# A change to a kernel

A Trainium2 kernel in raw Bass. Each change is traced through the code before it is run; then its result is given, and at the end why.

## The inputs

From the reference program:

~~~python
kernel_name = 'mk_flamingo_gated_d2_seqx_r8_3fe86b'
~~~

The reference program's inputs, by name, type and shape:

~~~text
x: float32 [16, 128, 256]
ctx_2048: float32 [16, 128, 256]
itok_BxS_0_1023: int32 [16, 128]
g_xattn: float32 [2]
g_ffn: float32 [2]
L0_xattn_ssm_kernel: float32 [16, 256]
L0_xattn_D: float32 [16]
L0_ffn_Wr: float32 [16, 256]
L0_ffn_bias: float32 [16]
L0_ffn_Wg: float32 [16, 256, 128]
L0_ffn_Wu: float32 [16, 256, 128]
L0_ffn_Wd: float32 [16, 128, 256]
L0_ffn_sWg: float32 [256, 128]
L0_ffn_sWu: float32 [256, 128]
L0_ffn_sWd: float32 [128, 256]
L1_xattn_W_kvc: float32 [256, 64]
L1_xattn_W_dq: float32 [256, 96]
L1_xattn_W_uq: float32 [96, 2048]
L1_xattn_W_qr: float32 [96, 1024]
L1_xattn_W_uk: float32 [64, 2048]
L1_xattn_W_kr: float32 [64, 64]
L1_xattn_W_uv: float32 [64, 2048]
L1_xattn_W_o: float32 [2048, 256]
L1_ffn_w1: float32 [682, 256]
L1_ffn_w3: float32 [682, 256]
L1_ffn_w2: float32 [256, 682]
~~~

## The kernel

This version passes the check below. Parts that the changes do not touch are left out, as marked.

~~~python
import concourse.bass as bass
from concourse import mybir
from contextlib import ExitStack
B, S, D = 16, 128, 256
NT = 16
DK = D // 128
E, I = 16, 128
NH0, HD0 = 16, 8
NB = 47
H, HD, KVC, QC, R = 16, 128, 64, 96, 64
HID = 682
NC = (HID + 127) // 128
# ... lines 13 to 17 left out
NEG = -1e30
LOOKBACK = 8
# ... lines 20 to 23 left out
C_ID, C_COS, C_SIN, C_K4 = 0, 128, 256, 384
C_TRI, C_THR, C_IOTA, C_BLK, C_UP = 512, 768, 784, 800, 800 + NB
C_J = C_UP + 128
C_B = C_J + HD0
C_P = C_B + B
NCF = C_P + 1
def flamingo_kernel(nc, x, ctxd, segT, gates, ssm, ssmD, WrT, rbias, Wg, Wu, Wd, sWg, sWu, sWd,
# ... lines 31 to 38 left out
    with ctx:
        def sb(name, shape, dt=f32):
            return ctx.enter_context(nc.sbuf_tensor(name, shape, dt))
        def sem(name):
            return ctx.enter_context(nc.semaphore(name))
        cf = sb("cf", [128, NCF])
        cb = sb("cb", [128, 256], bf16)
        ident, cosT, sinT = cf[:, C_ID:C_ID + 128], cf[:, C_COS:C_COS + 128], cf[:, C_SIN:C_SIN + 128]
        identb, trib = cb[:, 0:128], cb[:, 128:256]
        onesb = sb("onesb", [128, 128], bf16)
        onesf = sb("onesf", [128, 128])
        X = sb("X", [128, NT, D])
        XN = sb("XN", [128, NT, D])
        CT = sb("CT", [128, DK, NT, 128])
        QT = sb("QT", [128, DK, NT, 128])
# ... lines 54 to 58 left out
        Wr = sb("Wr", [128, DK, E])
# ... lines 60 to 64 left out
        R2 = sb("R2", [128, 1536])
        CW = sb("CW", [128, H // 2, D])
# ... lines 67 to 75 left out
        zk = sb("zk", [NH0, 384])
        dsb = sb("dsb", [NH0, 1])
        small = sb("small", [128, 64])
        small2 = sb("small2", [128, 128])
        wc = sb("wc", [128, 2, NT])
# ... lines 81 to 83 left out
        eid = sb("eid", [128, NB], i32)
        segi = sb("segi", [128, B], i32)
        segf = sb("segf", [128, B])
        AR = sb("AR", [128, 15872])
        def ar(lo, n):
            return AR[:, lo:lo + n]
        T = ar(0, 4096).rearrange("p (h l) -> p h l", h=NH0)
        kv = ar(8192, 2 * DK * NPAIR * B).rearrange("p (u k n) -> p u k n", u=2, k=DK)
        o = 8192 + 2 * DK * NPAIR * B
        prod = ar(o, 2 * DK * 64 * B).rearrange("p (u k n) -> p u k n", u=2, k=DK)
        K01 = ar(0, 2048).rearrange("p (b s) -> p b s", b=B)
        K10 = ar(2048, 2048).rearrange("p (b s) -> p b s", b=B)
        KVr = ar(4096, 1024).rearrange("p (b c) -> p b c", b=B)
        maskb = ar(5120, 1024).bitcast(bf16).rearrange("p (b k) -> p b k", b=B)
        RT = ar(6144, 2048)
        SG = 8192
        uqT = ar(SG, H * QC).rearrange("p (h c) -> p h c", h=H)
        ukT = ar(SG + 1536, H * KVC).rearrange("p (h c) -> p h c", h=H)
        uvT = ar(SG + 2560, H * KVC).rearrange("p (h c) -> p h c", h=H)
        wo = ar(SG + 3584, H * D).rearrange("p (h d) -> p h d", h=H)
        XNf = XN[:, :, :].rearrange("p t d -> p (t d)")
# ... lines 105 to 107 left out
        hh = XNf[:, 1792:2048].rearrange("p (u d) -> p u d", u=2)
        hT = XNf[:, 2048:2304].rearrange("p (u d) -> p u d", u=2)
        yb = XNf[:, 2304:3328].rearrange("p (u d) -> p u d", u=4)
# ... lines 111 to 119 stand in the diff
        Q = WE[:, 0:2048].rearrange("p (u h n) -> p u h n", u=2, h=2)
        P = WE[:, 2048:4096].rearrange("p (u i k) -> p u i k", u=2, i=8)
        PT = WE[:, 4096:6144].rearrange("p (u i k) -> p u i k", u=2, i=8)
        ra = WE[:, 6144:7168].rearrange("p (u n) -> p u n", u=2)
        rbm = WE[:, 7168:8192].rearrange("p (u n) -> p u n", u=2)
        CTf = CT[:, :, :, :].rearrange("p k t n -> p (k t n)")
        QTf = QT[:, :, :, :].rearrange("p k t n -> p (k t n)")
# ... lines 127 to 130 left out
        w1f = ar(SG, DK * HID).rearrange("p (k n) -> p k n", k=DK)
        w3f = ar(SG + DK * HID, DK * HID).rearrange("p (k n) -> p k n", k=DK)
        w2f = ar(SG + 2 * DK * HID, NC * D).rearrange("p (c d) -> p c d", c=NC)
        o = SG + 2 * DK * HID + NC * D
        w1q = ar(o, HID).bitcast(bf16).rearrange("p (k n) -> p k n", k=DK)
        w3q = ar(o + HID, HID).bitcast(bf16).rearrange("p (k n) -> p k n", k=DK)
        w2q = ar(o + 2 * HID, NC * D // 2).bitcast(bf16).rearrange("p (c d) -> p c d", c=NC)
# ... lines 138 to 146 left out
        wtmp = RT[:, 0:1536]
        rs = R2[:, 0:16].rearrange("p (u i) -> p u i", u=2)
        nm = R2[:, 16:32].rearrange("p (u i) -> p u i", u=2)
        mx = R2[:, 32:48].rearrange("p (u i) -> p u i", u=2)
        ri = R2[:, 48:64].rearrange("p (u i) -> p u i", u=2)
        PSt = ctx.enter_context(nc.psum_tensor("PS", [128, 8, 512], f32))
        def bank(k, n=1):
            return PSt[:, k, :] if n == 1 else PSt[:, k:k + n, :]
        Xn = nc.dram_tensor("Xn", [NT * 128, D], f32, kind="Internal").ap()
        YG = nc.dram_tensor("YG", [NB * 128, D], f32, kind="Internal").ap()
        Z = nc.dram_tensor("Z", [NH0, 384], f32, kind="Internal").ap()
# ... lines 158 to 167 left out
        s.x2 = sem("x2")
        s.x3 = sem("x3")
        s.yg0 = sem("yg0")
# ... lines 171 to 179 stand in the diff
        s.seg = sem("seg")
        s.xn2 = sem("xn2")
        s.xn_out = sem("xn_out")
        s.out_ready = sem("out_ready")
        s.sh_res = sem("sh_res")
# ... lines 185 to 187 left out
        s.qr_w = sem("qr_w")
        s.res2 = sem("res2")
        s.w_ffn = sem("w_ffn")
# ... lines 191 to 198 stand in the diff
        s.x_xp = sem("x_xp")
# ... lines 200 to 207 stand in the diff
        s.sh_silu = sem("sh_silu")
        s.xg_xp = sem("xg_xp")
        s.gu_ready = sem("gu_ready")
# ... lines 211 to 242 left out
        s.dn_ready = sem("dn_ready")
        s.g_hi = sem("g_hi")
        s.kv_ready = sem("kv_ready")
# ... lines 246 to 260 stand in the diff
        s.slots = sem("slots")
        s.slotsB = sem("slotsB")
        s.h_T = sem("h_T")
# ... lines 264 to 276 left out
        s.mask = sem("mask")
        s.kr_sb = sem("kr_sb")
        s.scale_sb = sem("scale_sb")
        s.scale_r = sem("scale_r")
        s.ternary = sem("ternary")
# ... lines 282 to 287 stand in the diff
        s.d_stats = sem("d_stats")
        s.rstd4 = sem("rstd4")
        s.rope_mul = sem("rope_mul")
# ... lines 291 to 298 stand in the diff
        ctx_in = [s.ctx0, s.ctx1, s.ctx2, s.ctx3]
        x_in = [s.x0, s.x1, s.x2, s.x3]
        yg_out = [s.yg0, s.yg1, s.yg2, s.yg3]
        block = ctx.enter_context(nc.Block())
        @block.sync
# ... lines 304 to 320 stand in the diff
                             (sWgu[:, :, 1, :], sWu.rearrange("(k p) c -> p k c", p=128)),
                             (sWdn[:, :], sWd)):
                sp.dma_start(dst, src).then_inc(s.shared_w, 16)
            for k in range(DK):
                for c, w in ((0, Wg), (1, Wu)):
                    sp.dma_start(WGU[:, k, :, c * I:(c + 1) * I],
                                 w.rearrange("e (k p) c -> k p e c", p=128)[k]).then_inc(s.moe_w, 16)
            sp.dma_start(WD, Wd.rearrange("e p d -> p e d")).then_inc(s.moe_w, 16)
            for a in range(2):
                sp.dma_start(Wk2[:, :, a, :], Wkvc.rearrange("(k p) c -> p k c", p=128)).then_inc(s.ab_w, 16)
                sp.dma_start(Wkr2[:, a, :], Wkr).then_inc(s.ab_w, 16)
            sp.dma_start(Wdqs[:, :, :], Wdq.rearrange("(k p) c -> p k c", p=128)).then_inc(s.ab_w, 16)
            sp.dma_start(segi[:, :], segT).then_inc(s.seg, 16)
            for t in range(NT):
                sp.wait_ge(s.xn2, t + 1)
                sp.dma_start(Xn[t * 128:(t + 1) * 128, :], XN[:, t, :]).then_inc(s.xn_out, 16)
            sp.wait_ge(s.out_ready, NT)
            for dst, src in ((uqT, WuqT), (ukT, WukT), (uvT, WuvT), (wo, Wo)):
                sp.dma_start(dst, src.rearrange("(h p) c -> p h c", p=128)).then_inc(s.ab_w, 16)
            for c in range(4):
                sp.wait_ge(s.sh_res, c + 1)
                for j in range(HD0):
                    dst = Xm.rearrange("b (h j) d -> j b h d", j=HD0)[j]
                    sp.dma_start(dst[:, 4 * c:4 * c + 4, :], X[j * B:(j + 1) * B, 4 * c:4 * c + 4, :]).then_inc(s.xm_out, 16)
            sp.wait_ge(s.xm_out, 4 * HD0 * 16)
            sp.dma_start(X[:, :, :], Xm.rearrange("b s d -> s b d")).then_inc(s.xin, 16)
            sp.wait_ge(s.y_blk, NB)
            sp.dma_start(WRA, Wqr).then_inc(s.qr_w, 16)
            sp.wait_ge(s.res2, B)
            sp.dma_start(w1f, w1T.rearrange("(k p) n -> p k n", p=128)).then_inc(s.w_ffn, 16)
            sp.dma_start(w3f, w3T.rearrange("(k p) n -> p k n", p=128)).then_inc(s.w_ffn, 16)
            sp.wait_ge(s.w_abs, 1)
            sp.dma_start(w2f[:, 0:NC - 1, :], w2T[0:(NC - 1) * 128, :].rearrange("(c p) d -> p c d", p=128)).then_inc(s.w_ffn, 16)
            sp.dma_start(w2f[0:HID - (NC - 1) * 128, NC - 1, :], w2T[(NC - 1) * 128:HID, :]).then_inc(s.w_ffn, 16)
            for b in range(B):
                sp.wait_ge(s.yout, b + 1)
                sp.dma_start(out[b], X[:, b, :]).then_inc(s.out_dma, 16)
# ... lines 358 to 368 stand in the diff
                                     scale=rstd[:, t:t + 1]).then_inc(signal, 1)
            for c in range(5):
                if c < 4:
# ... lines 372 to 374 left out
                if c >= 1:
                    for u in (2 * c - 2, 2 * c - 1):
                        act.wait_ge(s.x_xp, u + 1)
                        nc.scalar.activation(QT[:, :, 2 * u:2 * u + 2, :].rearrange("p k t n -> p t k n"),
                                             bank(6 + u % 2).rearrange("p (t k n) -> p t k n", t=2, k=DK), ACT.Copy).then_inc(s.x_T, 1)
            act.wait_ge(s.small, 16)
            nc.scalar.activation(tg[:, :], gt[:, :], ACT.Tanh).then_inc(s.tg_ready, 1)
# ... lines 382 to 391 stand in the diff
            for g in range(4):
                act.wait_ge(s.sh_up, g + 1)
                nc.scalar.activation(shs[:, g, :], bank(2 * (g % 2)), ACT.Silu).then_inc(s.sh_silu, 1)
            for n in range(NB + 4):
                if n < NB:
# ... lines 397 to 399 left out
                    nc.scalar.activation(xgT[:, n % 2, :, :], bank(n % 2)[:, 0:256].rearrange("p (k t) -> p k t", k=DK),
                                         ACT.Copy).then_inc(s.xg_T, 1)
                m = n - 1
                if 0 <= m < NB:
# ... lines 404 to 411 left out
            def latent(g, c):
                if c < 2:
                    act.wait_ge(s.xn3_xp, 2 * g + c + 1)
                    nc.scalar.activation(xbT[:, :, c * 256:(c + 1) * 256], bank(4).rearrange("p (k n) -> p k n", k=DK),
                                         ACT.Copy).then_inc(s.xn3_T, 1)
                else:
                    act.wait_ge(s.qc_ready, g + 1)
                    nc.scalar.activation(qc[g % 2], bank(4)[0:QC, :], ACT.Copy).then_inc(s.qc_sb, 1)
            def q_nope(u):
# ... lines 421 to 423 left out
                nc.scalar.activation(Q[0:64, u % 2, 0, :], bank(2)[0:64, :], ACT.Copy)
                nc.scalar.activation(Q[64:128, u % 2, 1, :], bank(2)[64:128, :], ACT.Copy).then_inc(s.q_n, 1)
# ... lines 426 to 434 left out
            for c in range(2):
                act.wait_ge(s.ab_ready, c + 1)
                nc.scalar.activation(WN[:, 4 * c:4 * c + 4, :, :], bank(4 + c)[0:QC, :].rearrange("p (m a c) -> p m a c", a=2, c=KVC),
                                     ACT.Copy).then_inc(s.ab_sb, 1)
            for c in range(4):
                act.wait_ge(s.cw_ready, c + 1)
                nc.scalar.activation(CW[:, 2 * c:2 * c + 2, :], bank(6 + c % 2).rearrange("p (m d) -> p m d", m=2),
                                     ACT.Copy).then_inc(s.cw_sb, 1)
            for c in range(2):
                act.wait_ge(s.kt_ready, c + 1)
                nc.scalar.activation(KVr[:, 8 * c:8 * c + 8, :], bank(6 + c).rearrange("p (b c) -> p b c", b=8), ACT.Copy).then_inc(s.kt_sb, 1)
            def split_rows(g, t):
# ... lines 447 to 449 left out
                nc.scalar.activation(xp[g % 2][0][:, :, t * 256:(t + 1) * 256],
                                     bank(t if g else 4).rearrange("p (k n) -> p k n", k=DK), ACT.Copy).then_inc(s.split_hi, 1)
# ... lines 452 to 455 left out
            for u in range(33):
                g, m = u // 8, u % 8
                if u >= 1:
# ... lines 459 to 461 left out
                    nc.scalar.activation(PT[:, (u - 1) % 2, 0:4, :], bank(5).rearrange("p (i q) -> p i q", i=4), ACT.Copy).then_inc(s.pt_a, 1)
# ... lines 463 to 472 left out
                if u >= 1:
# ... lines 474 to 476 left out
                    nc.scalar.activation(OT[(u - 1) // 8 % 2][:, (u - 1) % 8, :, :], bank(7).rearrange("p (b q) -> p b q", b=4),
                                         ACT.Copy).then_inc(s.ot_ready, 1)
# ... lines 479 to 488 left out
            for n in range(4 * NC):
# ... lines 490 to 499 left out
                nc.scalar.activation(gs[g % 2][0][0:m, c, :], gg[0:m, n % 2, :], ACT.Copy).then_inc(s.g_hi, 1)
                if c in (1, 2) and g < 3:
                    split_rows(g + 1, c - 1)
        @block.tensor
# ... lines 504 to 510 stand in the diff
                    pe.wait_ge(s.x_T, u - 1)
                for t in range(2):
                    for k in range(DK):
                        ins = tr(bank(6 + u % 2)[:, (2 * t + k) * 128:(2 * t + k + 1) * 128],
                                 XN[:, 2 * u + t, k * 128:(k + 1) * 128], ident)
                ins.then_inc(s.x_xp, 1)
            def conv(h):
                pe.wait_ge(s.kv_ready, h + 1)
                if h % 4 == 0:
                    pe.wait_ge(toep[h // 4], 16)
                if h >= 2:
                    pe.wait_ge(s.prod_raw, h - 1)
                p = 3 * (h % 2)
                for lo, dst, n0, n in ((0, bank(p)[:, 0:PA * B], 0, PA * B), (0, bank(p + 2)[:, 0:PB * B], PA * B, PB * B),
                                       (1, bank(p + 1)[:, 0:PA * B], 0, PA * B),
                                       (1, bank(p + 2)[:, PB * B:2 * PB * B], PA * B, PB * B)):
                    for k in range(lo + 1):
                        ins = mm(dst, T[:, h, (lo - k) * 128:(lo - k + 1) * 128], kv[:, h % 2, k, n0:n0 + n],
                                 start=(k == 0), stop=(k == lo))
                ins.then_inc(s.y_ready, 1)
            def token_sum(t):
                pe.wait_ge(s.prod_ready, t + 1)
# ... lines 533 to 573 stand in the diff
                    for k in range(DK):
# ... lines 575 to 601 stand in the diff
                ins = mm(bank(6)[:, v * B:(v + 1) * B], SP4[:, v, :], cf[:, C_B:C_B + B], start=True, stop=True)
            ins.then_inc(s.spread_ps, 1)
# ... lines 604 to 606 left out
            pe.wait_ge(s.sh_res, 4)
            experts = {}
            for n in range(NB + 3):
                if n < NB:
# ... lines 611 to 613 left out
                    for k in range(DK):
                        ins = tr(bank(n % 2)[:, k * 128:(k + 1) * 128], xg[:, n % 4, k * 128:(k + 1) * 128], ident)
                    ins.then_inc(s.xg_xp, 1)
                m = n - 1
                if 0 <= m < NB:
                    e = pe.value_load(eid[0:1, m:m + 1], min_val=0, max_val=E - 1)
# ... lines 620 to 623 left out
                    for k in range(DK):
                        ins = mm(bank(2 + m % 2)[:, 0:2 * I], xgT[:, m % 2, k, :], WGU[:, k, bass.ds(e, 1), :].rearrange("p e c -> p (e c)"),
# ... lines 626 to 628 left out
                if 0 <= m < NB:
# ... lines 630 to 632 left out
                    tr(bank(4 + m % 2)[:, 0:I], hh[:, m % 2, :], ident).then_inc(s.h_xp, 1)
# ... lines 634 to 661 left out
            def project(u):
# ... lines 663 to 667 left out
                mm(bank(2), WN[:, m, :, :].rearrange("p a c -> p (a c)"), qc[g % 2], start=True, stop=True).then_inc(s.proj_n, 1)
                if u:
                    pe.wait_ge(s.rope_read, u)
                mm(bank(3), WRA[:, m, :, :].rearrange("p a c -> p (a c)"), qc[g % 2], start=True, stop=True).then_inc(s.proj, 1)
# ... lines 672 to 709 left out
            pe.wait_ge(s.y_sb, NB)
# ... lines 711 to 723 left out
            for c in range(4):
                if c >= 2:
                    pe.wait_ge(s.cw_sb, c - 1)
                for i in range(4):
                    h = 4 * c + i
                    lo = 64 * (h % 2)
# ... lines 730 to 777 left out
            pe.wait_ge(s.mask, 2)
# ... lines 779 to 783 left out
            for u in range(33):
# ... lines 785 to 811 left out
                if u == FFN_SCALE:
                    pe.wait_ge(s.abs_sum, 3)
                    pe.wait_ge(s.res3, u - 8)
                    mm(bank(4)[:, 0:3], onesf[:, :], small[:, 32:35], start=True, stop=True).then_inc(s.scale_r, 1)
# ... lines 816 to 844 left out
        def _(pool):
# ... lines 846 to 851 left out
            def rsqrt(lo, n, wait, value, signal, shifted=False):
                pool.wait_ge(wait, value)
                nc.gpsimd.tensor_scalar(rstd[:, lo:lo + n], mv[:, lo:lo + n, 1], LN_EPS, None, ALU.add).then_inc(s.pool, 1)
                done[0] += 1
                pool.wait_ge(s.pool, done[0])
                ins = tt(rstd[:, lo:lo + n], rstd[:, lo:lo + n], mhalf[:, lo:lo + n], ALU.pow)
                if not shifted:
                    ins.then_inc(signal, 1)
                    return
                ins.then_inc(s.pool, 1)
                nc.gpsimd.tensor_scalar(shift[:, lo:lo + n], mv[:, lo:lo + n, 0], -1.0, None, ALU.mult).then_inc(s.pool, 1)
                done[0] += 2
                pool.wait_ge(s.pool, done[0])
                tt(shift[:, lo:lo + n], shift[:, lo:lo + n], rstd[:, lo:lo + n], ALU.mult).then_inc(signal, n)
            def products(h):
                pool.wait_ge(ctx_in[h // 4], 16)
                if h >= 2:
                    pool.wait_ge(s.y_ready, h - 1)
                for i in range(HD0):
                    n = i + 1
                    c = CT[:, :, h, :]
                    ins = tt(kv[:, h % 2, :, pair(i) * B:(pair(i) + n) * B].rearrange("p k (j b) -> p k j b", b=B),
                             c[:, :, 0:n * B].rearrange("p k (j b) -> p k j b", b=B),
                             c[:, :, i * B:(i + 1) * B].unsqueeze(2).to_broadcast([128, DK, n, B]), ALU.mult)
                ins.then_inc(s.kv_ready, 1)
            rsqrt(0, 4, s.ln1_stats, 1, s.rstd1, True)
            products(0)
            rsqrt(4, 4, s.ln1_stats, 2, s.rstd1, True)
            products(1)
            for c in (2, 3):
                rsqrt(4 * c, 4, s.ln1_stats, c + 1, s.rstd1, True)
# ... lines 883 to 890 stand in the diff
                if n >= 4:
                    pool.wait_ge(s.xg_xp, n - 3)
                pool.indirect_dma_start(out=xg[:, n % 4, :], out_offset=None, in_=Xn,
                                        in_offset=bass.IndirectOffsetOnAxis(ap=tok[:, n:n + 1], axis=0)).then_inc(xg_in[n % 4], 16)
            for i in range(4):
                pool.wait_ge(yg_out[i], 16 * ((NB - i + 3) // 4))
            pool.wait_ge(s.slotsB, 1)
            def gather(b):
                if b >= 4:
                    pool.wait_ge(s.res2, b - 3)
                for q in range(2):
                    pool.indirect_dma_start(out=gb[:, b % 4, q, :], out_offset=None, in_=YG,
                                            in_offset=bass.IndirectOffsetOnAxis(ap=slotB[:, q, b:b + 1], axis=0)).then_inc(gat[b % 4], 16)
            for b in range(4):
                gather(b)
            for b in range(4):
                rsqrt(b, 1, s.ln3_stats, b + 1, s.rstd3)
            for u in range(32):
                v = u - 2
                if 0 <= v < 24 and v % 8 < 4:
                    b = 4 * (v // 8 + 1) + v % 8
                    rsqrt(b, 1, s.ln3_stats, b + 1, s.rstd3)
                    pool.wait_ge(s.rstd3, b + 1)
                if v in (17, 25):
                    rsqrt(v // 8 * 4 - 8, 4, s.d_stats, v // 8 - 1, s.rstd4)
# ... lines 916 to 928 left out
            rsqrt(8, 4, s.d_stats, 3, s.rstd4)
            for n in range(4 * NC):
# ... lines 931 to 934 left out
                if n == NC - 1:
                    rsqrt(12, 4, s.d_stats, 4, s.rstd4)
        @block.vector
        def _(dve):
            tt = nc.vector.tensor_tensor
            ts = nc.vector.tensor_scalar
# ... lines 941 to 943 left out
            def link(ins):
                steps[0] += 1
                ins.then_inc(s.dve, 1)
                dve.wait_ge(s.dve, steps[0])
            def stats(t, wait_last, signal):
                link(nc.vector.bn_stats(st[:, t, :], X[:, t, :]))
                ins = nc.vector.bn_aggr(mv[:, t, :], st[:, t, :])
                if signal is not None:
# ... lines 952 to 965 stand in the diff
            L = RT[:, 0:256].rearrange("p (t e) -> p t e", t=NT)
            for h in range(NT + 1):
                if h < NT:
# ... lines 969 to 973 left out
                    pr = prod[:, h % 2, :, :].rearrange("p k (i j b) -> p k i j b", i=HD0, j=HD0)
                    q = QT[:, :, h, :].rearrange("p k (i b) -> p k i b", b=B)
                    p = 3 * (h % 2)
                    for i in range(HD0):
# ... lines 978 to 983 left out
                        ins = tt(pr[:, :, i, 0:i + 1, :], y, q[:, :, i, :].unsqueeze(2).to_broadcast([128, DK, i + 1, B]), ALU.mult)
                        if i:
                            ins = tt(pr[:, :, 0:i, i, :], y[:, :, 0:i, :], q[:, :, 0:i, :], ALU.mult)
                    ins.then_inc(s.prod_raw, 1)
                t = h - 1
                if 0 <= t < NT:
# ... lines 990 to 992 left out
                    stt(X[:, t, :], bank(6 + t % 2)[:, 0:256], tg[:, 0:1], X[:, t, :], ALU.mult, ALU.add).then_inc(s.res1, 1)
                if h < NT:
                    dve.wait_ge(s.prod_raw, h + 1)
                    tt(prod[:, h % 2, :, 0:512], prod[:, h % 2, :, 0:512], prod[:, h % 2, :, 512:1024], ALU.add).then_inc(s.prod_ready, 1)
                if 0 <= t < NT:
                    dve.wait_ge(s.res1, t + 1)
                    stats(t, None, s.ln2_stats)
            dve.wait_ge(s.lg_ready, 1)
            dve.wait_ge(s.shared_w, 5 * 16)
            tt(L, bank(4)[:, 0:256].rearrange("p (t e) -> p t e", t=NT), rb[:, :].unsqueeze(1).to_broadcast([128, NT, E]),
               ALU.add).then_inc(s.lg_sb, 1)
            dve.wait_ge(s.lg_sb, 1)
# ... lines 1005 to 1009 left out
            def shared_h(g):
                dve.wait_ge(s.sh_silu, g + 1)
                tt(shs[:, g, :], shs[:, g, :], bank(2 * (g % 2) + 1), ALU.mult).then_inc(s.sh_h, 1)
            link(red(m16, L, AX, ALU.max))
            tt(L, L, ob(m16), ALU.subtract).then_inc(s.max_sub, 1)
# ... lines 1015 to 1017 left out
            link(tt(L, L, ob(s16), ALU.mult))
            top = R2[:, 0:128].rearrange("p (t v) -> p t v", t=NT)
            idx = R2[:, 128:256].bitcast(u32).rearrange("p (t v) -> p t v", t=NT)
# ... lines 1021 to 1023 left out
            shared_h(0)
# ... lines 1025 to 1027 left out
            idf = R2[:, 256:288].rearrange("p (v t) -> p v t", v=2)
            link(nc.vector.tensor_copy(idf.rearrange("p v t -> p t v"), idx[:, :, 0:2]))
            oh = RT[:, 256:768].rearrange("p (v t e) -> p v t e", v=2, t=NT)
            for v in range(2):
                ins = tt(oh[:, v], ob(idf[:, v, :]), mb(cf[:, C_IOTA:C_IOTA + 16]), ALU.is_equal)
            link(ins)
            Mb = RT[:, 768:896].bitcast(bf16).rearrange("p (t e) -> p t e", t=NT)
            tt(Mb, oh[:, 0], oh[:, 1], ALU.add).then_inc(s.onehot, 1)
            shared_h(1)
            link(tt(m16, top[:, :, 0], top[:, :, 1], ALU.add))
            link(ts(m16, m16, W_EPS, None, ALU.add))
            link(nc.vector.reciprocal(m16, m16))
            link(ts(m16, m16, tg[:, 2:3], None, ALU.mult))
            for v in range(2):
                ins = tt(wc[:, v, :], top[:, :, v], m16, ALU.mult)
            link(ins)
            dve.wait_ge(s.counts, 1)
            rank = bank(6)[:, 0:256].rearrange("p (t e) -> p t e", t=NT)
            Rb = R2[:, 320:592].rearrange("p (t e) -> p t e", t=NT + 1)
# ... lines 1047 to 1052 stand in the diff
            link(red(nb_, tmp, AX, ALU.add))
            link(tt(tmp, cf[:, C_TRI:C_TRI + 256].rearrange("p (a b) -> p a b", a=16), mb(nb_), ALU.mult))
            link(red(sb_, tmp, AX, ALU.add))
            link(tt(en_, sb_, nb_, ALU.add))
# ... lines 1057 to 1066 stand in the diff
            link(ts(bits[:, 1], slot[:, :, :], 7, None, ALU.logical_shift_right))
# ... lines 1068 to 1092 stand in the diff
            link(red(ef, tb, AX, ALU.add))
# ... lines 1094 to 1101 stand in the diff
                    t = 4 * g + 2 * c
                    ins = stt(X[:, t:t + 2, :], bank((4, 0, 2, 4)[g] + c).rearrange("p (t d) -> p t d", t=2), tg[:, 2:3],
                              X[:, t:t + 2, :], ALU.mult, ALU.add)
                ins.then_inc(s.sh_res, 1)
            dve.wait_ge(s.spread_ps, 1)
# ... lines 1107 to 1121 stand in the diff
                    if n >= 2:
                        dve.wait_ge(s.h_xp, n - 1)
                    tt(hh[:, n % 2, :], sg[:, n % 2, :], bank(2 + n % 2)[:, I:2 * I], ALU.mult).then_inc(s.h_ready, 1)
                m = n - 1
                if 0 <= m < NB:
# ... lines 1127 to 1131 left out
                if 0 <= m < NB:
# ... lines 1133 to 1136 left out
            def combine(b):
# ... lines 1138 to 1140 left out
                link(stt(X[:, b, :], gb[:, b % 4, 0, :], wcB[:, 0, b:b + 1], X[:, b, :], ALU.mult, ALU.add))
                stt(X[:, b, :], gb[:, b % 4, 1, :], wcB[:, 1, b:b + 1], X[:, b, :], ALU.mult, ALU.add).then_inc(s.res2, 1)
# ... lines 1143 to 1149 left out
            def rope(u):
# ... lines 1151 to 1153 left out
                for dst, w in ((rbm, sinT), (ra, cosT)):
                    ins = tt(dst[:, u % 2, :].rearrange("p (b s) -> p b s", b=4), bank(3).rearrange("p (b s) -> p b s", b=4),
                             w.unsqueeze(1).to_broadcast([128, 4, 128]), ALU.mult)
# ... lines 1157 to 1159 left out
            def residual(i, b3):
# ... lines 1161 to 1163 left out
                stt(x_, bank(b3)[:, 0:128], tg[:, 1:2], x_, ALU.mult, ALU.add).then_inc(s.res3, 1)
# ... lines 1165 to 1168 left out
            def scales():
                dve.wait_ge(s.scale_r, 1)
                ts(sc, bank(4)[:, 0:3], 1.0 / (HID * D), None, ALU.mult).then_inc(s.scale_sb, 1)
                dve.wait_ge(s.scale_sb, 1)
                link(ts(small[:, 43:46], sc, 0.5, None, ALU.mult))
                link(ts(small[:, 46:49], sc, -0.5, None, ALU.mult))
                link(tt(small[:, 49:50], sc[:, 2:3], tg[:, 3:4], ALU.mult))
            def ternary(i, half):
                w, q, n = ((w1f, w1q, DK * HID), (w3f, w3q, DK * HID), (w2f, w2q, NC * D))[i]
                w, q = w.rearrange("p k n -> p (k n)"), q.rearrange("p k n -> p (k n)")
                low = wtmp[:, 0:n]
                if not half:
                    link(ts(low, w, small[:, 46 + i:47 + i], None, ALU.is_lt))
# ... lines 1182 to 1187 stand in the diff
                    ins = tt(R2[:, z * 512:(z + 1) * 512].rearrange("p (b s) -> p b s", b=4),
                             bank(2 + c % 2).rearrange("p (b s) -> p b s", b=4), w.unsqueeze(1).to_broadcast([128, 4, 128]), ALU.mult)
                ins.then_inc(s.kr_mul, 1)
                dve.wait_ge(s.kr_mul, c + 1)
                link(nc.vector.stream_shuffle(R2[:, 512:1024], R2[:, 512:1024], PARTNER))
                for lo, dst in ((64, K01), (0, K10)):
                    ins = tt(dst[lo:lo + 64, 4 * c:4 * c + 4, :].rearrange("p b s -> p (b s)"), R2[lo:lo + 64, 0:512],
                             R2[lo:lo + 64, 512:1024], ALU.add)
# ... lines 1196 to 1203 left out
            def split_rows(g, t):
                h = slice(t * 256, (t + 1) * 256)
                dve.wait_ge(s.split_hi, 2 * g + t + 1)
                tt(xp[g % 2][1][:, :, h], bank(t if g else 4).rearrange("p (k n) -> p k n", k=DK), xp[g % 2][0][:, :, h],
                   ALU.subtract).then_inc(s.split_lo, 1)
            def low_part(n):
# ... lines 1210 to 1212 left out
                tt(gs[g % 2][2][0:m, c, :], gr[0:m, c % 2, :], gs[g % 2][1][0:m, c, :], ALU.subtract).then_inc(s.g_lo, 1)
            def output(g, b, b3):
                dve.wait_ge(s.dn_ready, 4 * g + b + 1)
                stt(X[:, 4 * g + b, :], bank(b3)[:, 0:D], small[:, 49:50], X[:, 4 * g + b, :], ALU.mult, ALU.add).then_inc(s.yout, 1)
# ... lines 1217 to 1222 left out
            for u in range(33):
                if u < 32:
                    dve.wait_ge(s.s_ready, u + 1)
                    link(red(mx[:, u % 2, :], bank(0, 2).rearrange("p a (i k) -> p (a i) k", i=4), AX, ALU.max))
                    ts(nm[:, u % 2, :], mx[:, u % 2, :], -SCALE, None, ALU.mult).then_inc(s.max_ready, 1)
# ... lines 1228 to 1242 left out
                if u < 32:
                    dve.wait_ge(s.exp_done, u + 1)
                    link(nc.vector.reciprocal(ri[:, u % 2, :], rs[:, u % 2, :]))
                    tt(P[:, u % 2], P[:, u % 2], ri[:, u % 2, :].unsqueeze(2).to_broadcast([128, 8, 128]), ALU.mult).then_inc(s.p_norm, 1)
# ... lines 1247 to 1254 left out
            for n in range(4 * NC):
# ... lines 1256 to 1258 left out
                stt(gg[0:m, n % 2, :], bank(3 + 2 * (n % 2))[0:m, :], sc[0:m, 1:2], sl[0:m, n % 2, :], ALU.mult, ALU.mult).then_inc(s.g_ready, 1)
# ... lines 1260 to 1262 left out
                tt(gr[0:m, c % 2, :], gg[0:m, n % 2, :], gs[g % 2][0][0:m, c, :], ALU.subtract).then_inc(s.g_r, 1)
# ... lines 1264 to 1280 left out
def _constants():
    import numpy as np
    p = np.arange(128)
    cf = np.zeros((128, NCF), np.float32)
# ... lines 1285 to 1300 left out
def kernel(x, ctx_2048, itok_BxS_0_1023, g_xattn, g_ffn, L0_xattn_ssm_kernel, L0_xattn_D, L0_ffn_Wr, L0_ffn_bias,
# ... lines 1302 to 1316 left out
    cf = _constants()
# ... lines 1318 to 1335 left out
~~~

## The check

Each version is built for the chip and then run in the instruction-level simulator with its race detector on. The run must end, and the outputs must be finite and agree with the reference within bounds. A version can fail by a data race, a semaphore race, a deadlock, NaN or inf, wrong values, a read of memory that it has not written, or a refusal by the build. The simulator fills memory that was never written with NaN and refuses most reads of bytes that still belong to an earlier tile. The race detector takes semaphore waits and drains, with what follows from them, as order. Queue order serves between TensorE's matmuls and transposes, except in the row-tile case below; on another engine it does not order a compute instruction's write after an earlier compute instruction's read, whatever the distance. It also counts as data races, when nothing orders them, two engines on one PSUM bank and 32-partition quadrant, reads included; two matmuls from different row tiles of one tiling mode into one bank and quadrant; and two Pool instructions in which different Q7 cores both read or both write the same 16 partitions, the cores being counted from each operand's start partition. A wait on an engine's compute instruction covers its earlier compute instructions. Most reads of SBUF or PSUM bytes last written under another tensor's name are refused, padding included.

## Change 1, to the kernel above

~~~diff
--- before.py
+++ after.py
@@ -111,9 +111,10 @@
         gb = RT.rearrange("p (u s d) -> p u s d", u=4, s=2)
         place = ar(0, 2048).bitcast(bf16).rearrange("p (v t n) -> p v t n", v=2, t=NT)
         shs = ar(2048, 2048).rearrange("p (u n) -> p u n", u=4)
-        blkT = ar(4096, 16 * NB).bitcast(bf16).rearrange("p (v t n) -> p v t n", v=2, t=NT)
-        blkP = ar(4096 + 16 * NB, 16 * NB).bitcast(bf16).rearrange("p (v t n) -> p v t n", v=2, t=NT)
+        CWf = CW[:, :, :].rearrange("p m d -> p (m d)")
+        blkTP = CWf[:, 0:32 * NB].bitcast(bf16).rearrange("p (v t z n) -> p v t z n", v=2, t=NT, z=2)
         blk1 = RT[:, 1024:1024 + 16 * NB].bitcast(bf16).rearrange("p (v t n) -> p v t n", v=2, t=NT)
+        slf = R2[:, 288:320].rearrange("p (v t) -> p v t", v=2)
         posf = small2[:, 0:32].rearrange("p (v t) -> p v t", v=2)
         blkf = small2[:, 32:64].rearrange("p (v t) -> p v t", v=2)
         SP4 = R2[:, 1024:1536].rearrange("p (v n) -> p v n", v=4)
@@ -171,9 +172,10 @@
         s.yg1 = sem("yg1")
         s.yg2 = sem("yg2")
         s.yg3 = sem("yg3")
-        s.const = sem("const")
+        s.ident_in = sem("ident_in")
         s.zk_d = sem("zk_d")
         s.zk_out = sem("zk_out")
+        s.const = sem("const")
         s.shared_w = sem("shared_w")
         s.moe_w = sem("moe_w")
         s.ab_w = sem("ab_w")
@@ -191,8 +193,8 @@
         s.w_abs = sem("w_abs")
         s.yout = sem("yout")
         s.out_dma = sem("out_dma")
+        s.ssm = sem("ssm")
         s.zk_set = sem("zk_set")
-        s.ssm = sem("ssm")
         s.small = sem("small")
         s.rstd1 = sem("rstd1")
         s.xn1 = sem("xn1")
@@ -200,8 +202,9 @@
         s.x_T = sem("x_T")
         s.tg_ready = sem("tg_ready")
         s.rstd2 = sem("rstd2")
+        s.res1 = sem("res1")
+        s.xn2_T = sem("xn2_T")
         s.xn2_xp = sem("xn2_xp")
-        s.xn2_T = sem("xn2_T")
         s.max_sub = sem("max_sub")
         s.exp_r = sem("exp_r")
         s.sh_up = sem("sh_up")
@@ -246,15 +249,14 @@
         s.prod_raw = sem("prod_raw")
         s.y_ready = sem("y_ready")
         s.prod_ready = sem("prod_ready")
-        s.ln2_stats = sem("ln2_stats")
+        s.sh_h = sem("sh_h")
+        s.sh_dn = sem("sh_dn")
         s.lg_ready = sem("lg_ready")
-        s.sh_h = sem("sh_h")
         s.onehot = sem("onehot")
         s.counts = sem("counts")
+        s.lg_sb = sem("lg_sb")
         s.places = sem("places")
         s.tok_ps = sem("tok_ps")
-        s.lg_sb = sem("lg_sb")
-        s.sh_dn = sem("sh_dn")
         s.spread = sem("spread")
         s.cnt_read = sem("cnt_read")
         s.spread_ps = sem("spread_ps")
@@ -282,6 +284,8 @@
         s.memsets = sem("memsets")
         s.pool = sem("pool")
         s.ln1_stats = sem("ln1_stats")
+        s.ln2_stats = sem("ln2_stats")
+        s.pos = sem("pos")
         s.tokens = sem("tokens")
         s.ln3_stats = sem("ln3_stats")
         s.rstd3 = sem("rstd3")
@@ -291,8 +295,6 @@
         s.g_r = sem("g_r")
         s.g_mid = sem("g_mid")
         s.dve = sem("dve")
-        s.res1 = sem("res1")
-        s.pos = sem("pos")
         xg_in = [sem(f"xg_in{i}") for i in range(4)]
         toep = [sem(f"toep{i}") for i in range(4)]
         gat = [sem(f"gat{i}") for i in range(4)]
@@ -304,17 +306,27 @@
         def _(sp):
             def rows_in(c):
                 sp.dma_start(X[:, 4 * c:4 * c + 4, :], x[:, 4 * c:4 * c + 4, :]).then_inc(x_in[c], 16)
+            def context_in(c):
+                sp.dma_start(CT[:, :, 4 * c:4 * c + 4, :], ctxd[:, :, 4 * c:4 * c + 4, :]).then_inc(ctx_in[c], 16)
+            def toeplitz_in(c):
+                src = bass.AP(Z.tensor, 384 * 4 * c, [[1, 128], [384, 4], [1, 256]])
+                sp.dma_start(T[:, 4 * c:4 * c + 4, :], src).then_inc(toep[c], 16)
             rows_in(0)
-            sp.dma_start(cf[:, :], constf).then_inc(s.const, 16)
+            sp.dma_start(ident, constf[:, C_ID:C_ID + 128]).then_inc(s.ident_in, 16)
             sp.wait_ge(s.zk_d, 1)
             sp.dma_start(Z, zk[:, :]).then_inc(s.zk_out, 16)
             rows_in(1)
             sp.wait_ge(s.zk_out, 16)
-            for c in range(4):
-                src = bass.AP(Z.tensor, 384 * 4 * c, [[1, 128], [384, 4], [1, 256]])
-                sp.dma_start(T[:, 4 * c:4 * c + 4, :], src).then_inc(toep[c], 16)
-                if 1 <= c < 3:
-                    rows_in(c + 1)
+            toeplitz_in(0)
+            rows_in(2)
+            context_in(1)
+            rows_in(3)
+            toeplitz_in(1)
+            context_in(2)
+            sp.dma_start(cf[:, C_ID + 128:], constf[:, C_ID + 128:]).then_inc(s.const, 16)
+            toeplitz_in(2)
+            context_in(3)
+            toeplitz_in(3)
             for dst, src in ((rb[:, :], rbias.unsqueeze(0).to_broadcast([128, E])),
                              (Wr[:, :, :], WrT.rearrange("(k p) e -> p k e", p=128)),
                              (sWgu[:, :, 0, :], sWg.rearrange("(k p) c -> p k c", p=128)),
@@ -358,11 +370,10 @@
             sp.wait_ge(s.out_dma, B * 16)
         @block.scalar
         def _(act):
+            act.dma_start(dsb[:, :], ssmD.unsqueeze(1)).then_inc(s.ssm, 16)
             act.wait_ge(s.zk_set, 1)
             act.dma_start(zk[:, 127:383], ssm).then_inc(s.ssm, 16)
-            act.dma_start(dsb[:, :], ssmD.unsqueeze(1)).then_inc(s.ssm, 16)
-            for c in range(4):
-                act.dma_start(CT[:, :, 4 * c:4 * c + 4, :], ctxd[:, :, 4 * c:4 * c + 4, :]).then_inc(ctx_in[c], 16)
+            act.dma_start(CT[:, :, 0:4, :], ctxd[:, :, 0:4, :]).then_inc(ctx_in[0], 16)
             act.dma_start(gt[:, :], gates.unsqueeze(0).to_broadcast([128, 4])).then_inc(s.small, 16)
             def normalise(t, signal):
                 nc.scalar.activation(XN[:, t, :], X[:, t, :], ACT.Identity, bias=shift[:, t:t + 1],
@@ -382,10 +393,14 @@
             for t in range(NT):
                 act.wait_ge(s.rstd2, t + 1)
                 normalise(t, s.xn2)
-            for u in range(NT // 2):
-                act.wait_ge(s.xn2_xp, u + 1)
+                if 3 <= t < NT - 1:
+                    act.wait_ge(s.res1, t + 2)
+                    nc.scalar.activation(QT[:, :, t - 3, :], bank(6 + (t + 1) % 2)[:, 256:512].rearrange("p (k n) -> p k n", k=DK),
+                                         ACT.Copy).then_inc(s.xn2_T, 1)
+            for u in (6, 7):
+                act.wait_ge(s.xn2_xp, u - 5)
                 nc.scalar.activation(QT[:, :, 2 * u:2 * u + 2, :],
-                                     bank(u % 4).rearrange("p (t k n) -> p k t n", t=2, k=DK), ACT.Copy).then_inc(s.xn2_T, 1)
+                                     bank(u - 1).rearrange("p (t k n) -> p k t n", t=2, k=DK), ACT.Copy).then_inc(s.xn2_T, 1)
             act.wait_ge(s.max_sub, 1)
             L = RT[:, 0:256]
             nc.scalar.activation(L, L, ACT.Exp).then_inc(s.exp_r, 1)
@@ -504,7 +519,7 @@
         def _(pe):
             mm = nc.tensor.matmul
             tr = nc.tensor.transpose
-            pe.wait_ge(s.const, 16)
+            pe.wait_ge(s.ident_in, 16)
             def transpose_rows(u):
                 pe.wait_ge(s.xn1, 2 * u + 2)
                 if u >= 2:
@@ -533,41 +548,33 @@
                 if t == 0:
                     pe.wait_ge(s.x_T, NT // 2)
                 if t >= 2:
-                    pe.wait_ge(s.ln2_stats, t - 1)
+                    pe.wait_ge(s.res1, t - 1)
+                if t >= 6:
+                    pe.wait_ge(s.xn2_T, t - 5)
+                if t >= 4:
+                    pe.wait_ge(s.xn2, t - 3)
+                    for k in range(DK):
+                        tr(bank(6 + t % 2)[:, 256 + k * 128:256 + (k + 1) * 128], XN[:, t - 4, k * 128:(k + 1) * 128], ident)
                 for k in range(DK):
                     for i in range(4):
                         ins = mm(bank(6 + t % 2)[:, k * 128:(k + 1) * 128], prod[:, t % 2, k, i * 128:(i + 1) * 128], ident,
                                  start=(i == 0), stop=(i == 3))
                 ins.then_inc(s.out_ready, 1)
-            for u in range(4):
-                transpose_rows(u)
+            transpose_rows(0)
+            transpose_rows(1)
             for h in range(NT + 1):
                 if h < NT:
                     conv(h)
-                if h == 0:
-                    for u in range(4, NT // 2):
-                        transpose_rows(u)
+                for u in ((2, 3, 4, 5), (6, 7))[h] if h < 2 else ():
+                    transpose_rows(u)
                 if h >= 1:
                     token_sum(h - 1)
-            pe.wait_ge(s.prod_raw, NT)
-            pe.wait_ge(s.shared_w, 5 * 16)
-            for u in range(NT // 2 + 2):
-                if u < NT // 2:
-                    pe.wait_ge(s.xn2, 2 * u + 2)
-                    if u >= 4:
-                        pe.wait_ge(s.xn2_T, u - 3)
-                    for t in range(2):
-                        for k in range(DK):
-                            ins = tr(bank(u % 4)[:, (2 * t + k) * 128:(2 * t + k + 1) * 128], XN[:, 2 * u + t, k * 128:(k + 1) * 128], ident)
-                    ins.then_inc(s.xn2_xp, 1)
-                if u >= 2:
-                    pe.wait_ge(s.xn2_T, u - 1)
-                    for t in range(2 * u - 4, 2 * u - 2):
-                        for k in range(DK):
-                            ins = mm(bank(4)[:, t * E:(t + 1) * E], QT[:, k, t, :], Wr[:, k, :], start=(k == 0), stop=(k == DK - 1))
-            ins.then_inc(s.lg_ready, 1)
-            Mb = RT[:, 768:896].bitcast(bf16)
-            for g in range(4):
+            def logits(lo, hi):
+                for t in range(lo, hi):
+                    for k in range(DK):
+                        ins = mm(bank(4)[:, t * E:(t + 1) * E], QT[:, k, t, :], Wr[:, k, :], start=(k == 0), stop=(k == DK - 1))
+                return ins
+            def shared_up(g):
                 if g >= 2:
                     pe.wait_ge(s.sh_h, g - 1)
                 for c in range(2):
@@ -575,27 +582,47 @@
                         ins = mm(bank(2 * (g % 2) + c), sWgu[:, k, c, :], QT[:, k, 4 * g:4 * g + 4, :].rearrange("p t n -> p (t n)"),
                                  start=(k == 0), stop=(k == DK - 1))
                 ins.then_inc(s.sh_up, 1)
-                if g == 1:
-                    pe.wait_ge(s.onehot, 1)
-                    mm(bank(6)[:, 0:256], trib, Mb, start=True, stop=True)
-                    mm(bank(6)[:, 256:512], onesb[:, :], Mb, start=True, stop=True).then_inc(s.counts, 1)
-            pe.wait_ge(s.places, 1)
-            for z, w in enumerate((blkT, blkP)):
-                for v in range(2):
-                    for t in range(NT):
-                        ins = mm(bank(7)[:, z * NB:(z + 1) * NB], place[:, v, t, :], w[:, v, t, :],
-                                 start=(v == 0 and t == 0), stop=(v == 1 and t == NT - 1))
-            ins.then_inc(s.tok_ps, 1)
-            pe.wait_ge(s.lg_sb, 1)
-            for g in range(4):
+            def shared_down(g):
                 pe.wait_ge(s.sh_h, (1, 3, 4, 4)[g])
-                if g == 3:
-                    pe.wait_ge(s.sh_res, 1)
                 for t in range(4):
                     b4 = (4, 0, 2, 4)[g] + t // 2
                     ins = mm(bank(b4)[:, (t % 2) * 256:(t % 2 + 1) * 256], shs[:, g, t * 128:(t + 1) * 128], sWdn[:, :],
                              start=True, stop=True)
                 ins.then_inc(s.sh_dn, 1)
+            pe.wait_ge(s.prod_raw, NT)
+            pe.wait_ge(s.shared_w, 5 * 16)
+            pe.wait_ge(s.xn2_T, NT - 4)
+            logits(0, NT - 4)
+            shared_up(0)
+            for u in (6, 7):
+                pe.wait_ge(s.xn2, 2 * u + 2)
+                if u == 7:
+                    pe.wait_ge(s.res1, NT - 1)
+                for t in range(2):
+                    for k in range(DK):
+                        ins = tr(bank(u - 1)[:, (2 * t + k) * 128:(2 * t + k + 1) * 128], XN[:, 2 * u + t, k * 128:(k + 1) * 128], ident)
+                ins.then_inc(s.xn2_xp, 1)
+            pe.wait_ge(s.xn2_T, NT - 2)
+            logits(NT - 4, NT).then_inc(s.lg_ready, 1)
+            shared_up(1)
+            Mb = RT[:, 768:896].bitcast(bf16)
+            pe.wait_ge(s.onehot, 1)
+            mm(bank(6)[:, 0:256], trib, Mb, start=True, stop=True)
+            mm(bank(6)[:, 256:512], onesb[:, :], Mb, start=True, stop=True).then_inc(s.counts, 1)
+            shared_up(2)
+            shared_up(3)
+            pe.wait_ge(s.lg_sb, 1)
+            for g in range(3):
+                shared_down(g)
+            pe.wait_ge(s.res1, NT)
+            for v in range(2):
+                pe.wait_ge(s.places, v + 1)
+                for t in range(NT):
+                    ins = mm(bank(7)[:, 0:2 * NB], place[:, v, t, :], blkTP[:, v, t, :, :].rearrange("p z n -> p (z n)"),
+                             start=(v == 0 and t == 0), stop=(v == 1 and t == NT - 1))
+            ins.then_inc(s.tok_ps, 1)
+            pe.wait_ge(s.sh_res, 1)
+            shared_down(3)
             pe.wait_ge(s.spread, 1)
             pe.wait_ge(s.cnt_read, 1)
             for v in range(4):
@@ -883,8 +910,16 @@
             for h in range(NT):
                 if h + 2 < NT:
                     products(h + 2)
-                if h % 2:
-                    rsqrt(h - 1, 2, s.ln2_stats, h + 1, s.rstd2, True)
+                if h % 2 and h >= 3:
+                    rsqrt(h - 3, 2, s.ln2_stats, h - 1, s.rstd2, True)
+            rsqrt(NT - 2, 2, s.ln2_stats, NT, s.rstd2, True)
+            pool.wait_ge(s.pos, 1)
+            for v in range(4):
+                src = slf[:, v, :] if v < 2 else wc[:, v - 2, :]
+                ins = tt(SP4[:, v, :].rearrange("p (h j) -> p h j", j=HD0), src.unsqueeze(2).to_broadcast([128, NT, HD0]),
+                         cf[:, C_J:C_J + HD0].unsqueeze(1).to_broadcast([128, NT, HD0]), ALU.mult)
+            ins.then_inc(s.spread, 1)
+            pool.wait_ge(s.spread, 1)
             pool.wait_ge(s.xn_out, NT * 16)
             pool.wait_ge(s.tokens, 1)
             for n in range(NB):
@@ -952,14 +987,14 @@
                     ins.then_inc(signal, 1)
             def normalise(t, dst):
                 return ts(dst, X[:, t, :], mv[:, t, 0:1], rstd[:, t:t + 1], ALU.subtract, ALU.mult)
-            link(nc.vector.memset(zk[:, :], 0.0))
-            nc.vector.tensor_copy(dsb[:, :], zk[:, 0:1]).then_inc(s.zk_set, 1)
+            nc.vector.memset(zk[:, :], 0.0).then_inc(s.zk_set, 1)
             dve.wait_ge(s.ssm, 32)
             tt(zk[:, 127:128], zk[:, 127:128], dsb[:, :], ALU.add).then_inc(s.zk_d, 1)
             for c in range(4):
                 dve.wait_ge(x_in[c], 16)
                 for t in range(4 * c, 4 * c + 4):
                     stats(t, None, s.ln1_stats if t == 4 * c + 3 else None)
+            dve.wait_ge(s.ident_in, 16)
             dve.wait_ge(s.const, 16)
             link(nc.vector.tensor_copy(identb, ident))
             link(nc.vector.tensor_copy(trib, cf[:, C_UP:C_UP + 128]))
@@ -1047,6 +1082,7 @@
             link(nc.vector.memset(Rb[:, 0, :], 0.0))
             for t in range(NT):
                 link(tt(Rb[:, t + 1, :], bank(6)[:, 256 + t * 16:272 + t * 16], Rb[:, t, :], ALU.add))
+            shared_h(2)
             tmp = R2[:, 640:896].rearrange("p (a b) -> p a b", a=16)
             nb_, sb_, en_ = small[:, 0:16], small[:, 16:32], small[:, 48:64]
             link(tt(tmp, ob(Rb[:, NT, :]), mb(cf[:, C_THR:C_THR + 16]), ALU.is_gt))
@@ -1057,10 +1093,10 @@
             link(stt(Rb[:, 0:NT, :], mb(sb_), 128.0, Rb[:, 0:NT, :], ALU.mult, ALU.add))
             tt(Rb[:, 0:NT, :], rank, Rb[:, 0:NT, :], ALU.add).then_inc(s.cnt_read, 1)
             dve.wait_ge(s.cnt_read, 1)
-            slf = R2[:, 288:320].rearrange("p (v t) -> p v t", v=2)
             for v in range(2):
                 link(tt(tmp, oh[:, v], Rb[:, 0:NT, :], ALU.mult))
                 link(red(slf[:, v, :], tmp, AX, ALU.add))
+            shared_h(3)
             link(nc.vector.tensor_copy(slot[:, :, :], slf))
             bits = small2[:, 64:128].bitcast(i32).rearrange("p (a v t) -> p a v t", a=2, v=2)
             ts(bits[:, 0], slot[:, :, :], 127, None, ALU.bitwise_and)
@@ -1068,25 +1104,20 @@
             ts(posf, bits[:, 0], float(LOOKBACK // 2), None, ALU.add)
             nc.vector.tensor_copy(blkf, bits[:, 1]).then_inc(s.pos, 1)
             dve.wait_ge(s.pos, 1)
+            dve.wait_ge(s.sh_h, 4)
             blk_c = cf[:, C_BLK:C_BLK + NB].unsqueeze(1).to_broadcast([128, 32, NB])
             flat = "p v t n -> p (v t) n"
             link(tt(blk1.rearrange(flat), blk_c, blkf.rearrange("p v t -> p (v t)").unsqueeze(2).to_broadcast([128, 32, NB]), ALU.is_equal))
-            tt(place.rearrange(flat), cf[:, C_K4:C_K4 + 128].unsqueeze(1).to_broadcast([128, 32, 128]),
-               posf.rearrange("p v t -> p (v t)").unsqueeze(2).to_broadcast([128, 32, 128]), ALU.is_equal)
             for v in range(2):
-                tt(blkT[:, v], blk1[:, v], cf[:, C_IOTA:C_IOTA + NT].unsqueeze(2).to_broadcast([128, NT, NB]), ALU.mult)
-            ts(blkP, blk1, cf[:, C_P:C_P + 1], None, ALU.mult).then_inc(s.places, 1)
-            shared_h(2)
+                tt(blkTP[:, v, :, 0, :], blk1[:, v], cf[:, C_IOTA:C_IOTA + NT].unsqueeze(2).to_broadcast([128, NT, NB]), ALU.mult)
+                ts(blkTP[:, v, :, 1, :], blk1[:, v], cf[:, C_P:C_P + 1], None, ALU.mult)
+            for v in range(2):
+                tt(place[:, v], cf[:, C_K4:C_K4 + 128].unsqueeze(1).to_broadcast([128, NT, 128]),
+                   posf[:, v, :].unsqueeze(2).to_broadcast([128, NT, 128]), ALU.is_equal).then_inc(s.places, 1)
             part = R2[:, 896:896 + NB]
             dve.wait_ge(s.tok_ps, 1)
             link(nc.vector.tensor_copy(part, bank(7)[:, NB:2 * NB]))
             stt(tok[:, :], bank(7)[:, 0:NB], 128.0, part, ALU.mult, ALU.add).then_inc(s.tokens, 1)
-            for v in range(4):
-                src = slf[:, v, :] if v < 2 else wc[:, v - 2, :]
-                ins = tt(SP4[:, v, :].rearrange("p (h j) -> p h j", j=HD0), src.unsqueeze(2).to_broadcast([128, NT, HD0]),
-                         cf[:, C_J:C_J + HD0].unsqueeze(1).to_broadcast([128, NT, HD0]), ALU.mult)
-            ins.then_inc(s.spread, 1)
-            dve.wait_ge(s.spread, 1)
             tb = R2[:, 0:NB * E].rearrange("p (n e) -> p n e", e=E)
             ef = R2[:, 768:768 + NB]
             link(tt(tb, en_.unsqueeze(1).to_broadcast([128, NB, E]), cf[:, C_BLK:C_BLK + NB].unsqueeze(2).to_broadcast([128, NB, E]), ALU.is_le))
@@ -1094,8 +1125,6 @@
             link(ts(ef, ef, float(E - 1), None, ALU.min))
             nc.vector.tensor_copy(eid[:, :], ef).then_inc(s.slots, 1)
             dve.wait_ge(s.slots, 1)
-            shared_h(3)
-            dve.wait_ge(s.sh_h, 4)
             for g in range(4):
                 dve.wait_ge(s.sh_dn, g + 1)
                 for c in range(2):
@@ -1107,15 +1136,6 @@
             nc.vector.tensor_copy(slotB[:, :, :], bank(6)[:, 0:2 * B].rearrange("p (v b) -> p v b", v=2))
             nc.vector.tensor_copy(wcB[:, :, :], bank(6)[:, 2 * B:4 * B].rearrange("p (v b) -> p v b", v=2)).then_inc(s.slotsB, 1)
             dve.wait_ge(s.slotsB, 1)
-            dve.wait_ge(s.seg, 16)
-            link(nc.vector.tensor_copy(segf[:, :], segi[:, :]))
-            for c in range(2):
-                d = R2[:, 0:1024].rearrange("p (b k) -> p b k", b=8)
-                link(tt(d, cf[:, C_K4:C_K4 + 128].unsqueeze(1).to_broadcast([128, 8, 128]),
-                        segf[:, 8 * c:8 * c + 8].unsqueeze(2).to_broadcast([128, 8, 128]), ALU.subtract))
-                link(tt(d, d, d, ALU.mult))
-                ts(maskb[:, 8 * c:8 * c + 8, :], d, (LOOKBACK / 2.0) ** 2, NEG, ALU.is_gt, ALU.mult).then_inc(s.mask, 1)
-                dve.wait_ge(s.mask, c + 1)
             for n in range(NB + 2):
                 if n < NB:
                     dve.wait_ge(s.silu, n + 1)
@@ -1182,6 +1202,15 @@
                     return
                 stt(q, w, small[:, 43 + i:44 + i], low, ALU.is_gt, ALU.subtract).then_inc(s.ternary, 1)
                 dve.wait_ge(s.ternary, i + 1)
+            dve.wait_ge(s.seg, 16)
+            link(nc.vector.tensor_copy(segf[:, :], segi[:, :]))
+            for c in range(2):
+                d = R2[:, 0:1024].rearrange("p (b k) -> p b k", b=8)
+                link(tt(d, cf[:, C_K4:C_K4 + 128].unsqueeze(1).to_broadcast([128, 8, 128]),
+                        segf[:, 8 * c:8 * c + 8].unsqueeze(2).to_broadcast([128, 8, 128]), ALU.subtract))
+                link(tt(d, d, d, ALU.mult))
+                ts(maskb[:, 8 * c:8 * c + 8, :], d, (LOOKBACK / 2.0) ** 2, NEG, ALU.is_gt, ALU.mult).then_inc(s.mask, 1)
+                dve.wait_ge(s.mask, c + 1)
             for c in range(4):
                 dve.wait_ge(s.kr_ready, c + 1)
                 for z, w in enumerate((cosT, sinT)):
~~~

### Trace

1. The hunks, in order.
- Views: `blkT`/`blkP` give way to `blkTP` in `CW`; `slf = R2[:, 288:320]` becomes a shared name.
- Semaphores: `ident_in` is new, the others are only reordered.
- SP/ACT: the `cf` load is split into ident and the rest, three context loads move to SP, and `dsb` loads without `zk_set`.
- ACT: rows 0..11 of the second transpose are copied from `bank(6 + (t+1)%2)[:, 256:512]` inside the normalise loop; u = 6, 7 come from banks 5 and 6.
- PE: transposes are folded into `token_sum`; `logits`, `shared_up` and `shared_down` are reordered; `tok_ps` uses `blkTP` with two `places` counts.
- Pool: rsqrt lags by two, and the `SP4` spread moves here from DVE.
- DVE: no zero fill of `dsb`; `shared_h(2)` and `shared_h(3)` move up; `SP4` and its wait go; the mask block moves later.

2. Start-up. DVE does `memset(zk).then_inc(s.zk_set, 1)`, ACT waits on it and loads `zk[:, 127:383]`, and DVE waits `s.ssm, 32`, the total of both DMAs. `dsb` has one writer, covering all 16 values. SP waits `zk_d`, writes Z, waits `zk_out`, then issues the Toeplitz loads. Nothing earlier on SP depends on a later load, so no cycle forms.

3. Is `cf` beyond ident read before it lands? PE waits only `ident_in`. Its later read, `cf[:, C_B:C_B + B]`, follows `s.spread`, which follows `s.pos`, which follows DVE's `wait_ge(s.const, 16)`. Pool's read of `C_J` also follows `s.pos`. Both are ordered.

4. Banks 6 and 7 in the token loop.
- At t=4 PE waits `res1 >= 3` and `xn2 >= 1`, transposes row 0 into bank 6 columns 256..511, then accumulates into columns 0..255. The start flags clear bits, not data, as the Trainium skill's PSUM page states, and each group ends before the next begins.
- DVE reads columns 0..255 and raises `res1` to 5. ACT at t=3 waits `res1 >= 5`, then reads the upper half, so the two readers do not meet in the bank.
- At t=6 PE waits `res1 >= 5` and `xn2_T >= 1`, so both reads are over. At t=15 it waits `res1 >= 14` and `xn2_T >= 10`: row 9 came through token_sum 13, the same bank. That holds.
- ACT's last in-loop trip, t=14, takes row 11 from bank 7 and brings `xn2_T` to 12.

5. Does ACT overwrite QT rows that DVE still needs? At ACT trip t it writes row t-3 after `res1 >= t+2`. That increment is in DVE iteration h=t+2, whose products read row t+2, so row t-3 was finished earlier.

6. The PE tail.
- `prod_raw >= 16` frees banks 0..5. u=6 uses bank 5. u=7 uses bank 6 after `res1 >= 15` and `xn2_T >= 12`.
- The logits in bank 4 precede `lg_ready`; `shared_down(0)` in banks 4, 5 waits `lg_sb`.
- `shared_down(1)` in banks 0, 1 waits `sh_h >= 3`, and `shared_down(2)` in banks 2, 3 waits `sh_h >= 4`.
- `tok_ps` in bank 7 waits `res1 >= 16`. `shared_down(3)` waits `sh_res >= 1`, which DVE raises after `tok_ps` and `sh_dn >= 1`, both already issued.
- The chain `sh_up` 3 and 4, `sh_silu`, `shared_h(2)` and `(3)`, `pos` moves forward without a cycle.

7. Sizes. `CWf[:, 0:1504]` as bf16 holds 3008 elements, and 2*16*2*47 = 3008. CW has 2048 fp32 columns, so it fits. DVE writes all of `blkTP` before the `places` increments, and the name stays `CW`. The later ACT writes of CW follow `cw_ready`, a PE increment later than `tok_ps`.

8. The moved `SP4` block. The removed DVE lines carried `dve.wait_ge(s.spread, 1)` just before `tb`. Now Pool waits `s.pos`, reads `slf` at R2 columns 288..319 and `wc`, writes `SP4` at R2 columns 1024..1535 and raises `spread`. Pool's inputs are ready: `slf` and `wc` are written by DVE before `pos`.

9. What else writes `slf`'s bytes? `tb = R2[:, 0:NB * E]` is R2 columns 0..751, since 47*16 = 752. It contains 288..319. DVE's `link(tt(tb, ...))` follows `tokens` directly. Does something order it behind Pool's reads of `slf`?
- DVE's waits after `pos` are: its own `pos`, `sh_h >= 4` (its own increments), its own `dve` links, and `tok_ps >= 1`.
- In its tail, PE's waits before `tok_ps` are `xn2_T`, `xn2`, `res1`, `onehot`, `sh_h`, `lg_sb`, `places`, `shared_w`, `prod_raw`. None comes from Pool after `pos`.
- PE does `pe.wait_ge(s.spread, 1)` only after `tok_ps` and `shared_down(3)`. DVE learns of it at `spread_ps`, after `tb` has been written.

The stretch of DVE code from `pos` to `tb` is printed whole, so no hidden wait can close this.

10. Would timing make it safe? Pool may still be finishing `rsqrt(NT - 2, ...)` or its four spreads, and in practice it probably finishes long before `tok_ps`. Elapsed time is not order, though: the engines meet only through semaphores, and the check counts an unordered read and write as a data race. The read of `slf` and the write of `tb` overlap in bytes, on two engines, on every schedule.

11. The remaining places. The mask block now runs after the expert loop and uses R2 columns 0..1023; PE still waits `mask` 2. `part` at 896..942 and `ef` at 768..814 do not touch `slf` or `SP4`. Reads of `SP4` by PE follow `spread`.

12. Weighing. The bank sharing, the split constant load and the wait chains hold. The fault is the unordered pair: Pool's read of `slf` (R2 288..319) against DVE's write of `tb` (R2 0..751), left open when the `spread` wait went with the moved block. No cycle, illegal operand or unwritten read was found ahead of it. Values would likely still be right, so the race detector should be what reports it.

Verdict before the run: it fails with a data race (chance of passing: 4 in 100).

### Result

The version failed with a data race.

~~~text
RaceCondition: Single-core race (core 0)
WRITE(R2) without proper synchronization with prior op READ(R2) which is Pool instruction #185, but this WRITE is only synchronized with Pool instructions through #184.
Prior Instruction I-6509 :  PL TensorTensor wait:S[pos]>=1 out=[dt.float32@R2_set+1024:[[1536, 128], [1, 128]]] in=[dt.float32@R2_set+288:[[1536, 128], [1, 16], [0, 8]], dt.float32@cf_set+975:[[1000, 128], [0, 16], [1, 8]]] op=AluOpType.mult 
Current Instruction I-7778 : DVE TensorTensor out=[dt.float32@R2_set:[[1536, 128], [1, 752]]] in=[dt.float32@small_set+48:[[64, 128], [0, 47], [1, 16]], dt.float32@cf_set+800:[[1000, 128], [1, 47], [0, 16]]] op=AluOpType.is_le  update:S[dve]++1
~~~

## Trying a fix

Step 9 found this: Pool #185 is the v = 0 `SP4` product reading `slf` at R2+288, and DVE I-7778 is the 752-column `tb` write, covered only through #184. DVE needs a wait on `spread`, whose increment follows all four products, before that write.

~~~diff
--- before.py
+++ after.py
@@ -1119,4 +1119,5 @@
             link(nc.vector.tensor_copy(part, bank(7)[:, NB:2 * NB]))
             stt(tok[:, :], bank(7)[:, 0:NB], 128.0, part, ALU.mult, ALU.add).then_inc(s.tokens, 1)
+            dve.wait_ge(s.spread, 1)
             tb = R2[:, 0:NB * E].rearrange("p (n e) -> p n e", e=E)
             ef = R2[:, 768:768 + NB]
~~~

The `spread` increment sits on the last Pool product, so waiting for it covers both reads of `slf`. Pool reaches it after `rstd2` work and `pos`, neither of which needs `tb` or anything DVE does later, so no cycle forms. The count stays at one. The remaining risk is a second race that this one hid, most likely around the moved mask block, whose neighbours are partly left out. Chance of passing: 90 in 100.

The patched version passed the check.

The patched version passed, so one wait on `spread` before `tb` is enough for the check, and no second race was hidden behind this one; it was not run on a chip. The patch cures the fault and keeps the spread on Pool. It gives up only the freedom of DVE to start `tb` before the four products end. No other printed place needs the same wait.

## Why change 1 failed

The deciding rule is the check's: semaphore waits and what follows from them make order between engines. Before the change DVE did the spread itself and waited for it before `tb`. The v = 1 read of columns 304 to 319 was exposed too. A chip is exposed as well, since the Trainium skill's architecture page calls unsynchronised concurrent access a real hazard; a late Pool would spread overwritten slots.

The trace in hindsight. The forecast was right. Steps 8 and 9 decided it and hold; message and repair agree.

Step 10 is false where it says "Pool may still be finishing `rsqrt(NT - 2, ...)`". PE's u = 7 waits `xn2` 16, which needs `rstd2` 16; `lg_ready` follows, and DVE raises `pos` after that, so that `rsqrt` is over. Only the spreads can be late.

Step 10's "probably finishes long before `tok_ps`" and step 12's likely right values are guesses. Step 7's order for `cw_ready` and part of step 11's mask claim rest on left-out lines. The patched version's pass settles the doubts about `blkTP`, bank sharing and the mask move for the check only.

To carry over. When a block moves to another engine and its trailing wait goes with it, compare the bytes it reads and writes with the conflicting accesses of the old engine and of any other. For each that comes later, find a wait before it that covers the moved block, directly or through other waits.
